# Starting the first expert's activation chain and the second expert's weight split in the attention tail, with the expert-stage buffers placed on retired attention tensors

A Trainium2 kernel in raw Bass, reviewed for correctness before it was run.

## The reference

~~~python
import numpy as np
import jax
import jax.numpy as jnp
def _softmax(x, axis=-1):
    return jax.nn.softmax(x, axis=axis)
def _gelu(x):
    return jax.nn.gelu(x, approximate=True)
def _silu(x):
    return jax.nn.silu(x)
def _sigmoid(x):
    return jax.nn.sigmoid(x)
def _layernorm(x, axis=-1, eps=1e-05):
    m = jnp.mean(x, axis=axis, keepdims=True)
    v = jnp.var(x, axis=axis, keepdims=True)
    return (x - m) / jnp.sqrt(v + eps)
def _scatter_add(tgt, idx, src, axis=0):
    return tgt.at[idx].add(src)
def _segment_sum(src, seg, n):
    return jax.ops.segment_sum(src, seg, n)
kernel_name = 'mk_prb_d1_jaxref_r8_18aa20'
def setup_inputs(seed: int=0):
    np.random.seed(seed)
    _w = jnp.asarray
    def _L0_attn_setup():
        import jax, jax.numpy as jnp
        import numpy as np
        B, T, C = (4, 128, 256)
        H, DN, DR = (16, 128, 64)
        D = DN + DR
        Q_RANK, KV_RANK = (192, 64)
        ROPE_BASE = 10000.0
        def rope_cos_sin(seq_len, dim, dtype=jnp.float32):
            inv_freq = 1.0 / ROPE_BASE ** (jnp.arange(0, dim, 2, dtype=jnp.float32) / dim)
            t = jnp.arange(seq_len, dtype=jnp.float32)
            freqs = jnp.outer(t, inv_freq)
            return (jnp.cos(freqs).astype(dtype), jnp.sin(freqs).astype(dtype))
        def apply_rope(x, cos, sin):
            x1 = x[..., 0::2]
            x2 = x[..., 1::2]
            c = cos[None, :, None, :]
            s = sin[None, :, None, :]
            o1 = x1 * c - x2 * s
            o2 = x1 * s + x2 * c
            return jnp.stack([o1, o2], axis=-1).reshape(x.shape)
        key = jax.random.key(seed)
        ks = jax.random.split(key, 9)
        def g(k, shape, scale):
            return jax.random.normal(k, shape, dtype=jnp.float32) * scale
        return {'x': g(ks[0], (B, T, C), 1.0), 'wq_down': g(ks[1], (C, Q_RANK), C ** (-0.5)), 'wq_nope': g(ks[2], (Q_RANK, H * DN), Q_RANK ** (-0.5)), 'wq_rope': g(ks[3], (Q_RANK, H * DR), Q_RANK ** (-0.5)), 'wkv_down': g(ks[4], (C, KV_RANK), C ** (-0.5)), 'wv_up': g(ks[5], (KV_RANK, H * D), KV_RANK ** (-0.5)), 'wk_nope': g(ks[6], (KV_RANK, H * DN), KV_RANK ** (-0.5)), 'wk_rope': g(ks[7], (KV_RANK, H * DR), KV_RANK ** (-0.5)), 'wo': g(ks[8], (H * D, C), (H * D) ** (-0.5))}
    _L0_attn_in = _L0_attn_setup()
    def _L0_ffn_setup():
        import jax, jax.numpy as jnp
        import numpy as np
        TOP_K = 8
        def _masked_routing(router_logits):
            T, E = router_logits.shape
            sel_w, sel_e = jax.lax.top_k(router_logits, TOP_K)
            sel_w = jax.nn.softmax(sel_w.astype(jnp.float32), axis=1)
            rows = jnp.arange(T)[:, None]
            masked = jnp.zeros((T, E), dtype=jnp.float32).at[rows, sel_e].set(sel_w)
            count = jnp.zeros((E,), dtype=jnp.int32).at[sel_e.reshape(-1)].add(1)
            return (masked, count)
        key = jax.random.key(seed)
        k1, k2, k3, k4, k5 = jax.random.split(key, 5)
        B, S, H, E, I = (1, 256, 256, 32, 96)
        return {'hidden_states': jax.random.normal(k1, (B, S, H), dtype=jnp.float32), 'gate_w': jax.random.normal(k2, (E, H), dtype=jnp.float32) * H ** (-0.5), 'w_gate_proj': jax.random.normal(k3, (E, I, H), dtype=jnp.float32) * H ** (-0.5), 'w_up_proj': jax.random.normal(k4, (E, I, H), dtype=jnp.float32) * H ** (-0.5), 'w_down_proj': jax.random.normal(k5, (E, H, I), dtype=jnp.float32) * I ** (-0.5)}
    _L0_ffn_in = _L0_ffn_setup()
    _d = {'L0_attn_x': _L0_attn_in['x'], 'L0_attn_wq_down': _L0_attn_in['wq_down'], 'L0_attn_wq_nope': _L0_attn_in['wq_nope'], 'L0_attn_wq_rope': _L0_attn_in['wq_rope'], 'L0_attn_wkv_down': _L0_attn_in['wkv_down'], 'L0_attn_wv_up': _L0_attn_in['wv_up'], 'L0_attn_wk_nope': _L0_attn_in['wk_nope'], 'L0_attn_wk_rope': _L0_attn_in['wk_rope'], 'L0_attn_wo': _L0_attn_in['wo'], 'L0_ffn_gate_w': _L0_ffn_in['gate_w'], 'L0_ffn_w_gate_proj': _L0_ffn_in['w_gate_proj'], 'L0_ffn_w_up_proj': _L0_ffn_in['w_up_proj'], 'L0_ffn_w_down_proj': _L0_ffn_in['w_down_proj']}
    _x0 = _d['L0_attn_x']
    _d['L0_attn_x'] = jax.random.normal(jax.random.fold_in(jax.random.key(seed), 1), (2, 1024, 256), dtype=_x0.dtype)
    del _x0
    return _d
def reference(L0_attn_x, L0_attn_wq_down, L0_attn_wq_nope, L0_attn_wq_rope, L0_attn_wkv_down, L0_attn_wv_up, L0_attn_wk_nope, L0_attn_wk_rope, L0_attn_wo, L0_ffn_gate_w, L0_ffn_w_gate_proj, L0_ffn_w_up_proj, L0_ffn_w_down_proj):
    def _L0_attn_ref(x, wq_down, wq_nope, wq_rope, wkv_down, wv_up, wk_nope, wk_rope, wo):
        import jax, jax.numpy as jnp
        import numpy as np
        B, T, C = (4, 128, 256)
        H, DN, DR = (16, 128, 64)
        D = DN + DR
        Q_RANK, KV_RANK = (192, 64)
        ROPE_BASE = 10000.0
        def rope_cos_sin(seq_len, dim, dtype=jnp.float32):
            inv_freq = 1.0 / ROPE_BASE ** (jnp.arange(0, dim, 2, dtype=jnp.float32) / dim)
            t = jnp.arange(seq_len, dtype=jnp.float32)
            freqs = jnp.outer(t, inv_freq)
            return (jnp.cos(freqs).astype(dtype), jnp.sin(freqs).astype(dtype))
        def apply_rope(x, cos, sin):
            x1 = x[..., 0::2]
            x2 = x[..., 1::2]
            c = cos[None, :, None, :]
            s = sin[None, :, None, :]
            o1 = x1 * c - x2 * s
            o2 = x1 * s + x2 * c
            return jnp.stack([o1, o2], axis=-1).reshape(x.shape)
        b, t, c = x.shape
        q_latent = x @ wq_down
        kv_latent = x @ wkv_down
        q_c = (q_latent @ wq_nope).reshape(b, t, H, DN)
        q_r = (q_latent @ wq_rope).reshape(b, t, H, DR)
        v = (kv_latent @ wv_up).reshape(b, t, H, D)
        k_c = (kv_latent @ wk_nope).reshape(b, t, H, DN)
        k_r = (kv_latent @ wk_rope).reshape(b, t, H, DR)
        cos, sin = rope_cos_sin(t, DR, x.dtype)
        q_r = apply_rope(q_r, cos, sin)
        k_r = apply_rope(k_r, cos, sin)
        q = jnp.concatenate([q_c, q_r], axis=-1)
        k = jnp.concatenate([k_c, k_r], axis=-1)
        scale = 1.0 / D ** 0.5
        scores = jnp.einsum('bthd,bshd->bhts', q, k) * scale
        causal = jnp.tril(jnp.ones((t, t), dtype=bool))
        scores = jnp.where(causal[None, None], scores, jnp.finfo(scores.dtype).min)
        probs = jax.nn.softmax(scores, axis=-1)
        out = jnp.einsum('bhts,bshd->bthd', probs, v).reshape(b, t, H * D)
        return out @ wo
    def _L0_ffn_ref(hidden_states, gate_w, w_gate_proj, w_up_proj, w_down_proj):
        import jax, jax.numpy as jnp
        import numpy as np
        TOP_K = 8
        def _masked_routing(router_logits):
            T, E = router_logits.shape
            sel_w, sel_e = jax.lax.top_k(router_logits, TOP_K)
            sel_w = jax.nn.softmax(sel_w.astype(jnp.float32), axis=1)
            rows = jnp.arange(T)[:, None]
            masked = jnp.zeros((T, E), dtype=jnp.float32).at[rows, sel_e].set(sel_w)
            count = jnp.zeros((E,), dtype=jnp.int32).at[sel_e.reshape(-1)].add(1)
            return (masked, count)
        B, S, H = hidden_states.shape
        x = hidden_states.reshape(-1, H)
        router_logits = x @ gate_w.T
        masked_w, _count = _masked_routing(router_logits)
        g = jnp.einsum('th,eih->tei', x, w_gate_proj)
        u = jnp.einsum('th,eih->tei', x, w_up_proj)
        h = jax.nn.silu(g) * u
        h = h * masked_w[:, :, None]
        out = jnp.einsum('tei,ehi->th', h, w_down_proj)
        return out.reshape(B, S, H)
    x = L0_attn_x
    xn = _layernorm(x, axis=-1)
    x = x + _L0_attn_ref(xn, L0_attn_wq_down, L0_attn_wq_nope, L0_attn_wq_rope, L0_attn_wkv_down, L0_attn_wv_up, L0_attn_wk_nope, L0_attn_wk_rope, L0_attn_wo) + _L0_ffn_ref(xn, L0_ffn_gate_w, L0_ffn_w_gate_proj, L0_ffn_w_up_proj, L0_ffn_w_down_proj)
    return x
_drawn_inputs = setup_inputs
def setup_inputs(seed=0):
    import zlib
    import numpy as np
    out = dict(_drawn_inputs(seed))
    spreads = {}
    factors = {}
    for name, (base, spread) in spreads.items():
        noise = np.random.default_rng([zlib.crc32(name.encode()), seed]).standard_normal(out[name].shape)
        drawn = base * np.exp(spread * noise) if base else spread * noise
        out[name] = jnp.asarray(drawn.astype(out[name].dtype))
    for name, factor in factors.items():
        out[name] = (out[name] * factor).astype(out[name].dtype)
    return out
~~~

## The kernel before

This version passed the check below.

Parts that the change does not touch are left out, as marked.

~~~python
import numpy as np
import concourse.bass as bass
import concourse.mybir as mybir
from contextlib import ExitStack
F32 = mybir.dt.float32
F32R = mybir.dt.float32r
ALU = mybir.AluOpType
ACT = mybir.ActivationFunctionType
AXX, AXXY = mybir.AxisListType.X, mybir.AxisListType.XY
B, T, C = 2, 1024, 256
N = B * T
H, DN, DR = 16, 128, 64
D = DN + DR
QR, KVR = 192, 64
E, I, TOPK = 32, 96, 8
P = 128
NT = N // P
CH = 512
NCH = N // CH
TPC = CH // P
PAIRS = H // 2
SCALE = 1.0 / D ** 0.5
EPS = 1e-5
MASKED = -float(2 ** 120)
IT = E * I // P
PAIRSWAP = [x ^ 1 for x in range(32)]
# ... lines 27 to 29 left out
def tensors(nc, ctx, specs):
    return [ctx.enter_context(nc.sbuf_tensor(name, shape, dt)) for name, shape, dt in specs]
# ... lines 32 to 39 left out
def prepare(nc, d, keep):
    ctx = ExitStack()
    with ctx:
# ... lines 43 to 49 left out
        ps_t = [[ctx.enter_context(nc.psum_tensor(f"ps_t{h}{k}", [P, CH], F32)) for k in range(2)] for h in range(2)]
        ps_l = [ctx.enter_context(nc.psum_tensor(f"ps_l{k}", [P, CH], F32)) for k in range(3)]
        ps_n = ctx.enter_context(nc.psum_tensor("ps_n", [P, CH], F32))
        sem = lambda name: ctx.enter_context(nc.semaphore(name))
# ... lines 54 to 242 left out
        def _(pe):
            pe.wait_ge(ident_loaded, 16)
            def turn(g):
                ge(pe, xT_ready, 2 * (g - 1))
                for j in range(TPC):
                    t = g * TPC + j
                    pe.wait_ge(normed, t + 1)
                    for k in range(2):
                        nc.tensor.transpose(ps_t[g % 2][k][:, j * P:(j + 1) * P], xn[:, t, k * P:(k + 1) * P], ident[:, :]).then_inc(transposed, 1)
            def latents(g):
                s = slice(g * CH, (g + 1) * CH)
# ... lines 254 to 290 left out
            pe.wait_ge(a_first_loaded, 16)
            fold_nope(nc, keep["raw_a"], ps_t[0][0]).then_inc(folded, 1)
            latents(2)
            turn(3)
# ... lines 295 to 298 left out
ROUND = 1024
UNITS = ROUND // CH
SLOTS = 3
UP_AT, DOWN_AT, TW = C, 2 * C, 3 * C
TURN_EXPERTS = SLOTS * P // I
assert TURN_EXPERTS * I == SLOTS * P and IT % SLOTS == 0
def gate_or_up(nc, keep, out, q, tokens, w0):
    whi, wlo, xhi, xlo = keep["whi"][q], keep["wlo"][q], keep["xhi"], keep["xlo"]
    for k in range(2):
# ... lines 308 to 317 left out
ROUTED = 16 * 2
TILES = T // P
PROLOGUE = ["QR0", "KR0", "QL0", "QR1", "KR1", "QL1"]
STAGE = ["QR0", "Lp", "KR0", "QL0", "QR1", "KR1", "Yp0", "Yp1", "L0", "B", "QL1", "WA", "Y0", "Y1"]
TURNS = {"QR0": "W0", "KR0": "W1", "QL0": "W2", "QR1": "W3"}
SPARE = {"Lp": 0, "QR1": 0, "W3": 0, "KR0": 1, "KR1": 1, "W1": 1}
# ... lines 324 to 336 left out
FIRST, LATER, LAST = misc_order(first=True), misc_order(), misc_order(last=True)
AFTER_FIRST = len(PROLOGUE) + len(FIRST)
BEFORE_LAST = AFTER_FIRST + len(LATER) * (PAIRS - 2)
# ... lines 340 to 372 left out
TURNS_PER_S = turns_before(TILES)
U = 2 * TILES
# ... lines 375 to 378 left out
def attend(nc, d, keep):
    ctx = ExitStack()
    with ctx:
        khi, klo, kvn = keep["khi"], keep["klo"], keep["kvn"]
        qhi, qlo = ([keep[f"q{w}0"], [ctx.enter_context(nc.sbuf_tensor(f"q{w}1{e}", [P, T], F32R)) for e in range(2)]] for w in ("hi", "lo"))
# ... lines 384 to 394 left out
        prob = [[ctx.enter_context(nc.sbuf_tensor(f"prob{par}{e}", [P, (TILES - 1 + par) * P], F32)) for e in range(2)] for par in range(2)]
        pt = [ctx.enter_context(nc.sbuf_tensor(f"pt{par}", [P, 2, TILES - 1 + par, P], F32)) for par in range(2)]
        nm, lsum, linv = tensors(nc, ctx, [("nm", [P, 2], F32), ("lsum", [P, 2, TPC, 2], F32), ("linv", [P, 2, TPC, 2], F32)])
        yacc = keep["yacc"]
        bank = lambda name: ctx.enter_context(nc.psum_tensor(name, [P, CH], F32))
# ... lines 400 to 407 left out
        sem = lambda name: ctx.enter_context(nc.semaphore(name))
# ... lines 409 to 445 left out
        def _(sp):
# ... lines 447 to 453 left out
            sp.wait_ge(rope_sum, 4 * B * PAIRS)
            sp.dma_start(keep["xtf"][:, :, :], d["xT"][:, :, 0:ROUND]).then_inc(keep["xT_loaded"], 16)
            sp.wait_ge(a_split, 4 * PAIRS)
            sp.wait_ge(rope_in, 8 * B * PAIRS)
            for q in range(2):
                sp.dma_start(keep["raw"][q], d["e"][q]).then_inc(keep["w_loaded"][q], 16)
            sp.wait_ge(w_rows, NCH)
            for r in range(N // ROUND):
                sp.dma_start(d["wT"][r * E:(r + 1) * E, :], wst[:, r * ROUND:(r + 1) * ROUND]).then_inc(w_stored, 16)
            sp.dma_start(d["wT"][N // ROUND * E:, :], wst[0:TURN_EXPERTS, 0:ROUND]).then_inc(w_stored, 16)
            sp.wait_ge(w_stored, 16 * (N // ROUND + 1))
            load_routing(sp, d, keep["routing"][0], 0, 0, keep["routing_loaded"][0])
            sp.wait_ge(keep["xT_loaded"], 16)
            for q in range(2):
                sp.wait_ge(keep["w_loaded"][q], 16)
            sp.wait_ge(keep["routing_loaded"][0], ROUTED)
        @block.tensor
        def _(pe):
# ... lines 472 to 665 left out
            values(s, 1, t - 1)
            pe.wait_ge(keep["x_lo"], 2)
            pe.wait_ge(keep["expert_lo"], 1)
            pe.wait_ge(exp_done, s * U + 2 * t + 1)
            gate_or_up(nc, keep, ps_s[0][:, 0, :], 0, slice(0, CH), 0).then_inc(keep["gate_ready"], 1)
            for g in range(2):
                turn(s, t, 1, g)
            pe.wait_ge(widened, s * 2 + 2)
            pe.wait_ge(y_added, s * 4 + 2)
            spread(ps_x).then_inc(misc_ready, 1)
            gate_or_up(nc, keep, ps_s[0][:, 1, :], 0, slice(0, CH), UP_AT).then_inc(keep["up_ready"], 1)
            values(s, 1, t)
            gate_or_up(nc, keep, ps_s[1][:, 0, :], 0, slice(CH, 2 * CH), 0).then_inc(keep["gate_ready"], 1)
            gate_or_up(nc, keep, ps_s[1][:, 1, :], 0, slice(CH, 2 * CH), UP_AT).then_inc(keep["up_ready"], 1)
            pe.wait_ge(olo_done, 2 * s + 2)
            for m, out in enumerate((ps_x, ps_t[0])):
                out_products(out, m).then_inc(misc_ready, 1)
        @block.scalar
        def _(act):
# ... lines 685 to 698 left out
            def take_turned(s, t, e, g):
# ... lines 700 to 703 left out
                nc.scalar.activation(pt[t % 2][:, e, blocks[0]:blocks[-1] + 1, :].rearrange("p j q -> p (j q)"),
                                     ps_t[0][:, 0:len(blocks) * P], ACT.Copy).then_inc(copied[0], 1)
            def widen(s, c):
                act.wait_ge(linv_done, s * 2 + c + 1)
                ge(act, on_done, s * 2 + c)
                nc.scalar.activation(rec[:, :].rearrange("p (n o) -> p n o", o=64),
                                     linv[:, c, :, :].rearrange("p t (e o) -> p (t e) o", o=1).broadcast_to([P, 2 * TPC, 64]),
                                     ACT.Copy).then_inc(widened, 1)
            def take_reciprocals(n, ps):
                act.wait_ge(misc_ready, n + 1)
                nc.scalar.activation(rec[:, :], ps[:, :], ACT.Copy).then_inc(rec_copied, 1)
            def latent_hi(i, b, c, to_b):
                act.wait_ge(misc_ready, misc(i, b, f"QL{c}") + 1)
                ps = bank_of(b, f"QL{c}")
                cs = slice(c * CH, (c + 1) * CH)
                nc.scalar.activation(qhi[to_b][1][0:64, cs], ps[0:64, :], ACT.Copy).then_inc(hi_done, 1)
                nc.scalar.activation(qhi[to_b][0][64:P, cs], ps[64:P, :], ACT.Copy).then_inc(hi_done, 1)
            def rope_hi(s, c, to_b, which=(0, 1)):
                cs = slice(c * CH, (c + 1) * CH)
                for k in which:
                    g, to = 2 * c + k, khi if k else qhi
                    act.wait_ge(rope_sum, s * 4 + g + 1)
                    nc.scalar.activation(to[to_b][0][0:64, cs], t1[0:64, g, :], ACT.Copy).then_inc(hi_done, 1)
                    nc.scalar.activation(to[to_b][1][64:P, cs], t1[64:P, g, :], ACT.Copy).then_inc(hi_done, 1)
            def out_hi(s, c, last_y):
                act.wait_ge(on_done, s * 2 + c + 1)
                if last_y is not None:
                    act.wait_ge(misc_ready, last_y + 1)
                nc.scalar.activation(ohi[:, :], on[:, :], ACT.Copy).then_inc(ohi_done, 1)
            def store_turned(i, b, g):
                act.wait_ge(misc_ready, misc(i, b, f"W{g}") + 1)
                act.wait_ge(rope_lo, 8 * B * PAIRS)
                nc.scalar.activation(wst[:, g * CH:(g + 1) * CH], bank_of(b, f"W{g}")[0:E, :], ACT.Copy).then_inc(w_rows, 1)
            def body(i):
                for b in range(B):
# ... lines 739 to 741 left out
                    for t in range(TILES):
# ... lines 743 to 781 left out
                        if not more and t in (4, 5):
                            act.wait_ge(keep["xT_loaded"], 16)
                            nc.scalar.activation(keep["xhi"][t - 4][:, 0:ROUND], keep["xtf"][:, t - 4, :], ACT.Copy).then_inc(keep["x_hi"], 1)
                        if not more and t == TPC + 2:
                            act.wait_ge(keep["w_loaded"][0], 16)
                            nc.scalar.activation(keep["whi"][0], keep["raw"][0], ACT.Copy).then_inc(keep["expert_hi"], 1)
                        if t == TILES - 1 and is_first(i) and b == 0:
                            act.wait_ge(route_step, NT + 1)
                            nc.scalar.activation(shifted[:, :, :], shifted[:, :, :], ACT.Exp).then_inc(route_exp, 1)
            latent_hi(0, None, 1, 0)
            pairs_loop(act, body)
            s, t = 2 * PAIRS - 1, TILES - 1
            take_turned(s, t, 0, 0)
            widen(s, 1)
            take_turned(s, t, 1, 0)
            take_reciprocals(BEFORE_LAST + len(LAST), ps_x)
            out_hi(s, 1, BEFORE_LAST + len(LAST) - 1)
        @block.vector
        def _(dve):
            def rope_products(i, b, name, s):
                c = int(name[2])
                g = 2 * c + (name[0] == "K")
                ps = bank_of(b, name)
                ge(dve, rope_lo, (s - 1) * 8 + 2 * g + 2)
                dve.wait_ge(misc_ready, misc(i, b, name) + 1)
                nc.vector.tensor_tensor(t1[:, g, :], ps[:, :], cosv[:, c * CH:(c + 1) * CH], ALU.mult).then_inc(rope_in, 1)
                nc.vector.stream_shuffle(sh[:, g, :], ps[:, :], PAIRSWAP).then_inc(rope_in, 1)
            def latent_low(i, b, c, s, to_b):
                ps = bank_of(b, f"QL{c}")
                cs = slice(c * CH, (c + 1) * CH)
                dve.wait_ge(hi_done, s * 12 + 6 * c + 2)
                nc.vector.tensor_tensor(qlo[to_b][1][0:64, cs], ps[0:64, :], qhi[to_b][1][0:64, cs].bitcast(F32),
                                        ALU.subtract).then_inc(latent_lo, 1)
                nc.vector.tensor_tensor(qlo[to_b][0][64:P, cs], ps[64:P, :], qhi[to_b][0][64:P, cs].bitcast(F32),
                                        ALU.subtract).then_inc(latent_lo, 1)
            def split_a(i, b, p):
                dve.wait_ge(misc_ready, misc(i, b, "WA") + 1)
                nc.vector.tensor_copy(lhi[:, :], ps_x[:, 0:256]).then_inc(a_split, 1)
                dve.wait_ge(a_split, p * 4 + 1)
                nc.vector.tensor_tensor(llo[:, :], ps_x[:, 0:256], lhi[:, :].bitcast(F32), ALU.subtract).then_inc(a_split, 1)
                ge(dve, a_loaded, p * 16)
                nc.vector.tensor_copy(rhi[:, :], raw_a[:, 640:1024]).then_inc(a_split, 1)
                dve.wait_ge(a_split, p * 4 + 3)
                nc.vector.tensor_tensor(rlo[:, :], raw_a[:, 640:1024], rhi[:, :].bitcast(F32), ALU.subtract).then_inc(a_split, 1)
            def split_b(i, b):
                dve.wait_ge(misc_ready, misc(i, b, "B") + 1)
                nc.vector.tensor_copy(bhi[:, :], ps_x[:, 0:256]).then_inc(b_split, 1)
                dve.wait_ge(b_split, i * 2 + 1)
                nc.vector.tensor_tensor(blo[:, :], ps_x[:, 0:256], bhi[:, :].bitcast(F32), ALU.subtract).then_inc(b_split, 1)
            def maximum(s, t, e):
                halves = halves_of(t)
# ... lines 833 to 837 left out
            def take_turned(s, t, e, g):
# ... lines 839 to 842 left out
                nc.vector.tensor_copy(pt[t % 2][:, e, blocks[0]:blocks[-1] + 1, :].rearrange("p j q -> p (j q)"),
                                      ps_t[1][:, 0:len(blocks) * P]).then_inc(copied[1], 1)
            def invert(s, c):
                dve.wait_ge(exp_done, s * U + (c + 1) * 2 * TPC)
                ge(dve, rec_copied, s * 2 + c - 1)
                nc.vector.reciprocal(linv[:, c, :, :], lsum[:, c, :, :]).then_inc(linv_done, 1)
            def normalise(s, c):
                dve.wait_ge(rec_copied, s * 2 + c + 1)
                dve.wait_ge(pv_done, 2 * (s * TILES + (c + 1) * TPC))
                ge(dve, olo_done, s * 2 + c)
                nc.vector.tensor_tensor(on[:, :], ps_o[:, :], rec[:, :], ALU.mult).then_inc(on_done, 1)
            def add_out(n, ps, s, b, c, m):
                dve.wait_ge(misc_ready, n + 1)
                ge(dve, y_added, s * 4 + 2 * c + m - 4)
                first = (b * T + c * CH) // P + 2 * m
                held = yacc[:, first:first + 2, :].rearrange("p t c -> p (t c)")
                nc.vector.tensor_tensor(held, held, ps[:, :], ALU.add).then_inc(y_added, 1)
            def first_keys_low():
                for e, rows in ((0, slice(0, 64)), (1, slice(64, P))):
                    dve.wait_ge(hi_done, 6)
                    nc.vector.tensor_tensor(klo[0][e][rows, 0:CH], t1[rows, 1, :], khi[0][e][rows, 0:CH].bitcast(F32),
                                            ALU.subtract).then_inc(rope_lo, 1)
            def body(i):
                for b in range(B):
# ... lines 867 to 869 left out
                    for t in range(TILES):
# ... lines 871 to 918 left out
                        if not more and t == TILES - 1:
                            dve.wait_ge(keep["expert_hi"], 1)
                            nc.vector.tensor_tensor(keep["wlo"][0], keep["raw"][0], keep["whi"][0].bitcast(F32), ALU.subtract).then_inc(keep["expert_lo"], 1)
                        if is_first(i) and b == 0 and t in (5, 6, 7):
                            route_choice(t - 5)
                        if is_first(i) and b == 1 and t == 5:
                            route_weights()
            def route_choice(part):
# ... lines 927 to 929 left out
                elif part == 1:
                    dve.wait_ge(route_step, NT)
                    nc.vector.tensor_tensor(shifted[:, :, :], logits[:, :, :], top[:, :, 0:1].broadcast_to([P, NT, E]),
                                            ALU.subtract).then_inc(route_step, 1)
                else:
                    for t in range(NT):
                        nc.vector.match_replace(rest[:, t, :], top[:, t, :], logits[:, t, :], MASKED * 64).then_inc(route_step, 1)
            def route_weights():
# ... lines 938 to 940 left out
                dve.wait_ge(route_exp, 1)
                nc.vector.tensor_tensor(rest[:, :, :], rest[:, :, :], shifted[:, :, :], ALU.mult).then_inc(route_step, 1)
                dve.wait_ge(route_step, 2 * NT + 3)
                nc.vector.tensor_reduce(out=total[:, :], in_=rest[:, :, :], axis=AXX, op=ALU.add).then_inc(route_step, 1)
# ... lines 945 to 947 left out
                nc.vector.tensor_tensor(w2[:, :, :], rest[:, :, :], total[:, :].rearrange("p (n o) -> p n o", o=1).broadcast_to([P, NT, E]),
                                        ALU.mult).then_inc(route_step, 1)
            first_keys_low()
            rope_products(0, None, "QR1", 0)
            rope_products(0, None, "KR1", 0)
            for i in range(PAIRS):
                body(i)
            s, t = 2 * PAIRS - 1, TILES - 1
            n = BEFORE_LAST + len(LAST)
            invert(s, 1)
            take_turned(s, t, 0, 1)
            take_turned(s, t, 1, 1)
            normalise(s, 1)
            dve.wait_ge(ohi_done, s * 2 + 2)
            nc.vector.tensor_tensor(olo[:, :], on[:, :], ohi[:, :].bitcast(F32), ALU.subtract).then_inc(olo_done, 1)
            for m, ps in enumerate((ps_x, ps_t[0])):
                add_out(n + 1 + m, ps, s, 1, 1, m)
        @block.gpsimd
        def _(pool):
            def rope_sum_of(s, g):
                c = g // 2
                pool.wait_ge(rope_in, s * 8 + 2 * g + 2)
                nc.gpsimd.tensor_tensor(sh[:, g, :], sh[:, g, :], sinv[:, c * CH:(c + 1) * CH], ALU.mult).then_inc(rope_sin, 1)
                pool.wait_ge(rope_sin, s * 4 + g + 1)
                nc.gpsimd.tensor_tensor(t1[:, g, :], t1[:, g, :], sh[:, g, :], ALU.add).then_inc(rope_sum, 1)
            def rope_low(s, g, to_b, before):
                c = g // 2
                cs = slice(c * CH, (c + 1) * CH)
                hi, lo = (khi, klo) if g % 2 else (qhi, qlo)
                pool.wait_ge(*before)
                if before[0] is not rope_sum:
                    pool.wait_ge(rope_sum, s * 4 + g + 1)
                pool.wait_ge(hi_done, s * 12 + 6 * c + 2 + 2 * (g % 2 + 1))
                for e, rows in ((0, slice(0, 64)), (1, slice(64, P))):
                    ge(pool, rope_lo, s * 8 + 2 * g + e)
                    nc.gpsimd.tensor_tensor(lo[to_b][e][rows, cs], t1[rows, g, :], hi[to_b][e][rows, cs].bitcast(F32),
                                            ALU.subtract).then_inc(rope_lo, 1)
                pool.wait_ge(rope_lo, s * 8 + 2 * g + 2)
            def out_low(s, c):
                pool.wait_ge(ohi_done, s * 2 + c + 1)
                nc.gpsimd.tensor_tensor(olo[:, :], on[:, :], ohi[:, :].bitcast(F32), ALU.subtract).then_inc(olo_done, 1)
            def body(i):
                for b in range(B):
# ... lines 991 to 1002 left out
                    else:
                        for k in range(2):
                            pool.wait_ge(keep["x_hi"], k + 1)
                            nc.gpsimd.tensor_tensor(keep["xlo"][k][:, 0:ROUND], keep["xtf"][:, k, :],
                                                    keep["xhi"][k][:, 0:ROUND].bitcast(F32), ALU.subtract).then_inc(keep["x_lo"], 1)
                    out_low(s, 0)
                    if more:
                        rope_low(s + 1, 1, 1 - b, (olo_done, s * 2 + 1))
                        rope_low(s + 1, 2, 1 - b, (olo_done, s * 2 + 1))
                        rope_low(s + 1, 3, 1 - b, (olo_done, s * 2 + 1))
            for g in (2, 3):
                rope_sum_of(0, g)
            for g in (2, 3):
                rope_low(0, g, 0, (rope_sum, 4))
            pairs_loop(pool, body)
def mix(nc, d, keep, out):
    ctx = ExitStack()
    with ctx:
        yacc, w2, ident = keep["yacc"], keep["w2"], keep["ident"]
        xtf, xhi, xlo = (keep[name] for name in ("xtf", "xhi", "xlo"))
        raw, whi, wlo, routing = (keep[name] for name in ("raw", "whi", "wlo", "routing"))
        for held, name, width, dt in ((raw, "raw", TW, F32), (whi, "whi", TW, F32R), (wlo, "wlo", TW, F32R),
                                      (routing, "routing", ROUND, F32)):
            for q in range(len(held), SLOTS):
                held.append(ctx.enter_context(nc.sbuf_tensor(f"{name}{q}", [P, width], dt))[:, :])
        gs, hf, hh, hl = tensors(nc, ctx, [
            ("gs", [P, 2, CH], F32), ("hf", [P, 2, CH], F32), ("hh", [P, 2, CH], F32R), ("hl", [P, 2, CH], F32R)])
        bank = lambda name: ctx.enter_context(nc.psum_tensor(name, [P, CH], F32))
        ps_g, ps_u = ([keep["ps_s"][c][:, k, :] for c in range(UNITS)] for k in range(2))
        ps_y = [[bank(f"ps_y{c}{k}") for k in range(2)] for c in range(UNITS)]
        sem = lambda name: ctx.enter_context(nc.semaphore(name))
        x_loaded, w_loaded = keep["xT_loaded"], keep["w_loaded"]
        routing_loaded = keep["routing_loaded"]
        x_hi, x_lo, expert_hi, expert_lo = (keep[n] for n in ("x_hi", "x_lo", "expert_hi", "expert_lo"))
        gate_ready, up_ready, silu_done, gated, h_done, h_hi, h_lo, down_done = (
            keep["gate_ready"], keep["up_ready"], sem("silu_done"), sem("gated"), sem("h_done"),
            sem("h_hi"), sem("h_lo"), sem("down_done"))
        y_summed, stored = sem("y_summed"), sem("stored")
        block = ctx.enter_context(nc.Block())
        UR = IT * UNITS
        ROUNDS = N // ROUND
        TR = ROUND // P
        ov = out.rearrange("(n p) c -> p n c", p=P)
        def tiles_loop(engine, body):
            body(0)
            with engine.Fori(1, IT // SLOTS) as i:
                body(i)
        @block.sync
        def _(sp):
            for q in range(2, SLOTS):
                sp.dma_start(raw[q], d["e"][q]).then_inc(w_loaded[q], 16)
            for q in range(1, SLOTS):
                load_routing(sp, d, routing[q], q, 0, routing_loaded[q])
            for r in range(ROUNDS):
                def body(i):
                    for q in range(SLOTS):
                        sp.wait_ge(expert_lo, i * SLOTS + (r * IT + q + 1))
                        sp.dma_start(raw[q], d["e"][i * SLOTS + (q + SLOTS)]).then_inc(w_loaded[q], 16)
                        if not isinstance(i, int) or r or q:
                            before = (q - 1) % SLOTS
                            sp.wait_ge(gated, i * (SLOTS * UNITS) + (r * UR + q * UNITS))
                            load_routing(sp, d, routing[before], before, i + (r * (IT // SLOTS) + (q > 0)), routing_loaded[before])
                    if isinstance(i, int) and r + 1 < ROUNDS:
                        sp.wait_ge(x_lo, 2 * (r + 1))
                        sp.dma_start(xtf[:, :, :], d["xT"][:, :, (r + 1) * ROUND:(r + 2) * ROUND]).then_inc(x_loaded, 16)
                    if isinstance(i, int) and r:
                        sp.wait_ge(y_summed, r * 4)
# ... lines 1070 to 1076 left out
            for q in range(SLOTS):
                sp.wait_ge(w_loaded[q], 16 * (1 + ROUNDS * (IT // SLOTS)))
                sp.wait_ge(routing_loaded[q], ROUTED * ((q < SLOTS - 1) + ROUNDS * (IT // SLOTS)))
        @block.tensor
        def _(pe):
            def down(r, i, q, c, first):
                pe.wait_ge(h_lo, i * (SLOTS * UNITS) + (r * UR + q * UNITS + c + 1))
                if first:
                    ge(pe, y_summed, (r - 1) * 4 + 2 * c + 2 if r else 0)
                wide = slice(DOWN_AT, DOWN_AT + C)
                for t in range(TPC):
                    tokens, to = slice(t * P, (t + 1) * P), ps_y[c][t // 2][:, (t % 2) * C:(t % 2 + 1) * C]
                    nc.tensor.matmul(to, hh[:, c, tokens], whi[q][:, wide], start=first and t % 2 == 0, stop=False, skip_group_check=True)
                    nc.tensor.matmul(to, hh[:, c, tokens], wlo[q][:, wide], start=False, stop=False, skip_group_check=True)
                    mm = nc.tensor.matmul(to, hl[:, c, tokens], whi[q][:, wide], start=False, stop=True, skip_group_check=True)
                mm.then_inc(down_done, 1)
            for r in range(ROUNDS):
                pe.wait_ge(x_lo, 2 * r + 2)
                def body(i):
                    for q in range(SLOTS):
                        for c in range(UNITS):
                            n = i * (SLOTS * UNITS) + (r * UR + q * UNITS + c)
                            tokens = slice((r * UNITS + c) * CH, (r * UNITS + c + 1) * CH)
                            if c == 0:
                                pe.wait_ge(expert_lo, i * SLOTS + (r * IT + q + 1))
                            if not (isinstance(i, int) and r == 0 and q == 0):
                                ge(pe, silu_done, n - 1)
                                gate_or_up(nc, keep, ps_g[c], q, tokens, 0).then_inc(gate_ready, 1)
                                ge(pe, h_done, n - 1)
                                gate_or_up(nc, keep, ps_u[c], q, tokens, UP_AT).then_inc(up_ready, 1)
                            if c:
                                down(r, i, q, c - 1, isinstance(i, int) and q == 0)
                            elif q:
                                down(r, i, q - 1, UNITS - 1, isinstance(i, int) and q == 1)
                            elif not isinstance(i, int):
                                down(r, i - 1, SLOTS - 1, UNITS - 1, False)
                            elif r:
                                down(r - 1, IT // SLOTS - 1, SLOTS - 1, UNITS - 1, False)
                tiles_loop(pe, body)
            down(ROUNDS - 1, IT // SLOTS - 1, SLOTS - 1, UNITS - 1, False)
        @block.scalar
        def _(act):
            def split_x(r):
                act.wait_ge(x_loaded, 16 * (r + 1))
                for k in range(2):
                    nc.scalar.activation(xhi[k][:, r * ROUND:(r + 1) * ROUND], xtf[:, k, :], ACT.Copy).then_inc(x_hi, 1)
            def split_weights(turn, q, n):
                act.wait_ge(w_loaded[q], turn * 16 + 16)
                ge(act, down_done, n * UNITS - UNITS * (SLOTS - 1))
                nc.scalar.activation(whi[q], raw[q], ACT.Copy).then_inc(expert_hi, 1)
            for r in range(ROUNDS):
                def body(i):
                    for q in range(SLOTS):
                        for c in range(UNITS):
                            n = i * (SLOTS * UNITS) + (r * UR + q * UNITS + c)
                            act.wait_ge(gate_ready, n + 1)
                            ge(act, h_done, n - 1)
                            nc.scalar.activation(gs[:, c, :], ps_g[c][:, :], ACT.Silu).then_inc(silu_done, 1)
                            if c == 0:
                                split_weights(i + (r * (IT // SLOTS) + (q == SLOTS - 1)), (q + 1) % SLOTS, i * SLOTS + (r * IT + q + 1))
                            act.wait_ge(h_done, n + 1)
                            nc.scalar.activation(hh[:, c, :], hf[:, c, :], ACT.Copy).then_inc(h_hi, 1)
                    if isinstance(i, int) and r + 1 < ROUNDS:
                        split_x(r + 1)
                tiles_loop(act, body)
        @block.vector
        def _(dve):
            def split_x(r):
                for k in range(2):
                    dve.wait_ge(x_hi, 2 * r + k + 1)
                    at = slice(r * ROUND, (r + 1) * ROUND)
                    nc.vector.tensor_tensor(xlo[k][:, at], xtf[:, k, :], xhi[k][:, at].bitcast(F32), ALU.subtract).then_inc(x_lo, 1)
            def split_weights(q, n):
                dve.wait_ge(expert_hi, n + 1)
                nc.vector.tensor_tensor(wlo[q], raw[q], whi[q].bitcast(F32), ALU.subtract).then_inc(expert_lo, 1)
            def take_sums(r, c):
                dve.wait_ge(down_done, (r + 1) * UR - (UNITS - 1 - c))
                for k in range(2):
                    at = r * TR + c * TPC + 2 * k
                    held = yacc[:, at:at + 2, :].rearrange("p t c -> p (t c)")
                    nc.vector.tensor_tensor(held, held, ps_y[c][k][:, :], ALU.add).then_inc(y_summed, 1)
            for r in range(ROUNDS):
                def body(i):
                    for q in range(SLOTS):
                        for c in range(UNITS):
                            n = i * (SLOTS * UNITS) + (r * UR + q * UNITS + c)
                            dve.wait_ge(silu_done, n + 1)
                            dve.wait_ge(routing_loaded[q], i * ROUTED + (r * (IT // SLOTS) + 1) * ROUTED)
                            nc.vector.tensor_tensor(gs[:, c, :], gs[:, c, :], routing[q][:, c * CH:(c + 1) * CH], ALU.mult).then_inc(gated, 1)
                            dve.wait_ge(gated, n + 1)
                            dve.wait_ge(up_ready, n + 1)
                            ge(dve, h_lo, n - 1)
                            nc.vector.tensor_tensor(hf[:, c, :], gs[:, c, :], ps_u[c][:, :], ALU.mult).then_inc(h_done, 1)
                            if c == 0:
                                split_weights((q + 1) % SLOTS, i * SLOTS + (r * IT + q + 1))
                            if isinstance(i, int) and r and q == 0 and c == 0:
                                take_sums(r - 1, UNITS - 1)
                    if isinstance(i, int) and r + 1 < ROUNDS:
                        split_x(r + 1)
                tiles_loop(dve, body)
                take_sums(r, 0)
                if r == ROUNDS - 1:
                    take_sums(r, UNITS - 1)
        @block.gpsimd
        def _(pool):
            for r in range(ROUNDS):
                def body(i):
                    for q in range(SLOTS):
                        for c in range(UNITS):
                            n = i * (SLOTS * UNITS) + (r * UR + q * UNITS + c)
                            pool.wait_ge(h_hi, n + 1)
                            ge(pool, down_done, n - 1)
                            nc.gpsimd.tensor_tensor(hl[:, c, :], hf[:, c, :], hh[:, c, :].bitcast(F32), ALU.subtract).then_inc(h_lo, 1)
                tiles_loop(pool, body)
def build(nc, d, out):
    ctx = ExitStack()
    with ctx:
        keep = {}
        for name, shape, dt in (("ident", [P, P], F32), ("w2", [P, NT, E], F32), ("yacc", [P, NT, C], F32),
                                ("q1hi", [P, N], F32R), ("q1lo", [P, N], F32R), ("q2", [P, N], F32R), ("kv", [P, N], F32R),
                                ("keys0", [P, 4, T], F32R), ("t1", [P, 4, CH], F32), ("xtf", [P, 2, ROUND], F32),
                                ("cosv", [P, T], F32), ("sinv", [P, T], F32), ("raw_a", [P, 1024], F32)):
            keep[name] = ctx.enter_context(nc.sbuf_tensor(name, shape, dt))
        keep["xhi"], keep["xlo"] = (keep["q1hi"], keep["q1lo"]), (keep["q2"], keep["kv"])
        keep["routing"] = [keep["sinv"][:, 0:ROUND]]
        keep["raw"] = [keep[name][:, 0:TW] for name in ("raw_a", "cosv")]
        keep["whi"], keep["wlo"] = [keep["keys0"][:, 2, 0:TW]], [keep["keys0"][:, 3, 0:TW]]
        assert T >= TW and T >= ROUND
        for name in ("xT_loaded", "x_hi", "x_lo", "expert_hi", "expert_lo", "gate_ready", "up_ready"):
            keep[name] = ctx.enter_context(nc.semaphore(name))
        keep["routing_loaded"] = [ctx.enter_context(nc.semaphore(f"routing_loaded{q}")) for q in range(SLOTS)]
        keep["w_loaded"] = [ctx.enter_context(nc.semaphore(f"w_loaded{q}")) for q in range(SLOTS)]
        with ExitStack() as inner:
            for name, shape, dt in (("kvn", [P, NT, KVR], F32), ("logits", [P, NT, E], F32),
                                    ("causal", [P, T], F32), ("raw_b", [96, 1280], F32),
                                    ("rhi", [P, 384], F32R), ("rlo", [P, 384], F32R), ("lhi", [P, 256], F32R), ("llo", [P, 256], F32R)):
                keep[name] = inner.enter_context(nc.sbuf_tensor(name, shape, dt))
            for w in ("khi", "klo"):
                keep[w] = [[keep["keys0"][:, 2 * (w == "klo") + e, :] for e in range(2)]]
                keep[w] += [[inner.enter_context(nc.sbuf_tensor(f"{w}{b}{e}", [P, T], F32R)) for e in range(2)] for b in range(1, B)]
            keep["a_split"] = inner.enter_context(nc.semaphore("a_split"))
            keep["causal_loaded"] = inner.enter_context(nc.semaphore("causal_loaded"))
            for w in ("qhi", "qlo"):
                keep[w + "0"] = [inner.enter_context(nc.sbuf_tensor(f"{w}0{e}", [P, T], F32R)) for e in range(2)]
            for name in ("misc_ready", "rope_in", "rope_sin", "rope_sum", "hi_done", "latent_lo", "rope_lo"):
                keep[name] = inner.enter_context(nc.semaphore(name))
            prepare(nc, d, keep)
            keep["ps_s"] = [ctx.enter_context(nc.psum_tensor(f"ps_s{e}", [P, 2, CH], F32)) for e in range(2)]
            attend(nc, d, keep)
        mix(nc, d, keep, out)
def laid_out(inputs):
    g = {k: np.asarray(v) for k, v in inputs.items()}
    wqd, wkvd = g["L0_attn_wq_down"], g["L0_attn_wkv_down"]
    wl = np.concatenate([wqd, wqd[:, P:], wkvd, wkvd], axis=1)
    wkg = np.concatenate([wkvd, g["L0_ffn_gate_w"].T], axis=1)
    rows = lambda w: np.ascontiguousarray(w.reshape(2, P, -1).transpose(1, 0, 2))
# ... lines 1233 to 1259 left out
    pair_rows = np.tile(np.repeat(np.arange(DR // 2), 2), 2)
# ... lines 1261 to 1269 left out
def kernel(**inputs):
# ... lines 1271 to 1274 left out
    d = {k[3:]: nc.dram_tensor(k, v.shape, mybir.dt.from_np(v.dtype), kind="ExternalInput").ap() for k, v in arrays.items()}
    d["xT"] = nc.dram_tensor("xT_scratch", [P, 2, N], F32, kind="Internal").ap()
    d["wT"] = nc.dram_tensor("wT_scratch", [N // ROUND * E + TURN_EXPERTS, ROUND], F32, kind="Internal").ap()
    out = nc.dram_tensor("out_0", [N, C], F32, kind="ExternalOutput").ap()
# ... lines 1279 to 1282 left out
~~~

## The change

The end of attention leaves ScalarE, VectorE and GpSimd with idle stretches, while the first expert's gate and up products already sit in PSUM. The change runs the Silu of both first units, the routing multiply, the up multiply and the high/low split of the first hidden block there, together with the split of the second expert's weights. To make that possible, `gs` and `hf` move onto `t1`, `hh` and `hl` onto `qhi0`, and the second weight slot onto the batch-0 keys. The mix stage skips the work already done, and TensorE opens with the second expert's gate and up products, taking the first expert's down products between them.

~~~diff
--- before.py
+++ after.py
@@ -794,9 +794,19 @@
             take_turned(s, t, 0, 0)
             widen(s, 1)
             take_turned(s, t, 1, 0)
             take_reciprocals(BEFORE_LAST + len(LAST), ps_x)
+            def silu(c):
+                act.wait_ge(keep["gate_ready"], c + 1)
+                act.wait_ge(w_stored, 16 * (N // ROUND + 1))
+                nc.scalar.activation(keep["gs"][:, c, :], ps_s[c][:, 0, :], ACT.Silu).then_inc(keep["silu_done"], 1)
+            silu(0)
             out_hi(s, 1, BEFORE_LAST + len(LAST) - 1)
+            act.wait_ge(keep["w_loaded"][1], 16)
+            nc.scalar.activation(keep["whi"][1], keep["raw"][1], ACT.Copy).then_inc(keep["expert_hi"], 1)
+            silu(1)
+            act.wait_ge(keep["h_done"], 1)
+            nc.scalar.activation(keep["hh"][:, 0, :], keep["hf"][:, 0, :], ACT.Copy).then_inc(keep["h_hi"], 1)
         @block.vector
         def _(dve):
             def rope_products(i, b, name, s):
                 c = int(name[2])
@@ -957,12 +967,21 @@
             invert(s, 1)
             take_turned(s, t, 0, 1)
             take_turned(s, t, 1, 1)
             normalise(s, 1)
+            gs, hf = keep["gs"], keep["hf"]
+            dve.wait_ge(keep["silu_done"], 1)
+            dve.wait_ge(keep["routing_loaded"][0], ROUTED)
+            nc.vector.tensor_tensor(gs[:, 0, :], gs[:, 0, :], keep["routing"][0][:, 0:CH], ALU.mult).then_inc(keep["gated"], 1)
             dve.wait_ge(ohi_done, s * 2 + 2)
             nc.vector.tensor_tensor(olo[:, :], on[:, :], ohi[:, :].bitcast(F32), ALU.subtract).then_inc(olo_done, 1)
-            for m, ps in enumerate((ps_x, ps_t[0])):
-                add_out(n + 1 + m, ps, s, 1, 1, m)
+            dve.wait_ge(keep["gated"], 1)
+            dve.wait_ge(keep["up_ready"], 1)
+            nc.vector.tensor_tensor(hf[:, 0, :], gs[:, 0, :], ps_s[0][:, 1, :], ALU.mult).then_inc(keep["h_done"], 1)
+            add_out(n + 1, ps_x, s, 1, 1, 0)
+            dve.wait_ge(keep["expert_hi"], 2)
+            nc.vector.tensor_tensor(keep["wlo"][1], keep["raw"][1], keep["whi"][1].bitcast(F32), ALU.subtract).then_inc(keep["expert_lo"], 1)
+            add_out(n + 2, ps_t[0], s, 1, 1, 1)
         @block.gpsimd
         def _(pool):
             def rope_sum_of(s, g):
                 c = g // 2
@@ -1014,8 +1033,10 @@
                 rope_sum_of(0, g)
             for g in (2, 3):
                 rope_low(0, g, 0, (rope_sum, 4))
             pairs_loop(pool, body)
+            pool.wait_ge(keep["h_hi"], 1)
+            nc.gpsimd.tensor_tensor(keep["hl"][:, 0, :], keep["hf"][:, 0, :], keep["hh"][:, 0, :].bitcast(F32), ALU.subtract).then_inc(keep["h_lo"], 1)
 def mix(nc, d, keep, out):
     ctx = ExitStack()
     with ctx:
         yacc, w2, ident = keep["yacc"], keep["w2"], keep["ident"]
@@ -1024,20 +1045,19 @@
         for held, name, width, dt in ((raw, "raw", TW, F32), (whi, "whi", TW, F32R), (wlo, "wlo", TW, F32R),
                                       (routing, "routing", ROUND, F32)):
             for q in range(len(held), SLOTS):
                 held.append(ctx.enter_context(nc.sbuf_tensor(f"{name}{q}", [P, width], dt))[:, :])
-        gs, hf, hh, hl = tensors(nc, ctx, [
-            ("gs", [P, 2, CH], F32), ("hf", [P, 2, CH], F32), ("hh", [P, 2, CH], F32R), ("hl", [P, 2, CH], F32R)])
+        gs, hf, hh, hl = (keep[name] for name in ("gs", "hf", "hh", "hl"))
         bank = lambda name: ctx.enter_context(nc.psum_tensor(name, [P, CH], F32))
         ps_g, ps_u = ([keep["ps_s"][c][:, k, :] for c in range(UNITS)] for k in range(2))
         ps_y = [[bank(f"ps_y{c}{k}") for k in range(2)] for c in range(UNITS)]
         sem = lambda name: ctx.enter_context(nc.semaphore(name))
         x_loaded, w_loaded = keep["xT_loaded"], keep["w_loaded"]
         routing_loaded = keep["routing_loaded"]
         x_hi, x_lo, expert_hi, expert_lo = (keep[n] for n in ("x_hi", "x_lo", "expert_hi", "expert_lo"))
         gate_ready, up_ready, silu_done, gated, h_done, h_hi, h_lo, down_done = (
-            keep["gate_ready"], keep["up_ready"], sem("silu_done"), sem("gated"), sem("h_done"),
-            sem("h_hi"), sem("h_lo"), sem("down_done"))
+            keep["gate_ready"], keep["up_ready"], keep["silu_done"], keep["gated"], keep["h_done"],
+            keep["h_hi"], keep["h_lo"], sem("down_done"))
         y_summed, stored = sem("y_summed"), sem("stored")
         block = ctx.enter_context(nc.Block())
         UR = IT * UNITS
         ROUNDS = N // ROUND
@@ -1098,14 +1118,20 @@
                             n = i * (SLOTS * UNITS) + (r * UR + q * UNITS + c)
                             tokens = slice((r * UNITS + c) * CH, (r * UNITS + c + 1) * CH)
                             if c == 0:
                                 pe.wait_ge(expert_lo, i * SLOTS + (r * IT + q + 1))
-                            if not (isinstance(i, int) and r == 0 and q == 0):
-                                ge(pe, silu_done, n - 1)
-                                gate_or_up(nc, keep, ps_g[c], q, tokens, 0).then_inc(gate_ready, 1)
-                                ge(pe, h_done, n - 1)
-                                gate_or_up(nc, keep, ps_u[c], q, tokens, UP_AT).then_inc(up_ready, 1)
-                            if c:
+                            opening = isinstance(i, int) and r == 0
+                            if opening and q == 0:
+                                continue
+                            ge(pe, silu_done, n - 1)
+                            gate_or_up(nc, keep, ps_g[c], q, tokens, 0).then_inc(gate_ready, 1)
+                            if opening and q == 1 and c:
+                                down(r, i, 0, 1, True)
+                            ge(pe, h_done, n - 1)
+                            gate_or_up(nc, keep, ps_u[c], q, tokens, UP_AT).then_inc(up_ready, 1)
+                            if opening and q == 1 and c == 0:
+                                down(r, i, 0, 0, True)
+                            elif c:
                                 down(r, i, q, c - 1, isinstance(i, int) and q == 0)
                             elif q:
                                 down(r, i, q - 1, UNITS - 1, isinstance(i, int) and q == 1)
                             elif not isinstance(i, int):
@@ -1128,11 +1154,15 @@
                 def body(i):
                     for q in range(SLOTS):
                         for c in range(UNITS):
                             n = i * (SLOTS * UNITS) + (r * UR + q * UNITS + c)
-                            act.wait_ge(gate_ready, n + 1)
-                            ge(act, h_done, n - 1)
-                            nc.scalar.activation(gs[:, c, :], ps_g[c][:, :], ACT.Silu).then_inc(silu_done, 1)
+                            opening = isinstance(i, int) and r == 0 and q == 0
+                            if opening and c == 0:
+                                continue
+                            if not opening:
+                                act.wait_ge(gate_ready, n + 1)
+                                ge(act, h_done, n - 1)
+                                nc.scalar.activation(gs[:, c, :], ps_g[c][:, :], ACT.Silu).then_inc(silu_done, 1)
                             if c == 0:
                                 split_weights(i + (r * (IT // SLOTS) + (q == SLOTS - 1)), (q + 1) % SLOTS, i * SLOTS + (r * IT + q + 1))
                             act.wait_ge(h_done, n + 1)
                             nc.scalar.activation(hh[:, c, :], hf[:, c, :], ACT.Copy).then_inc(h_hi, 1)
@@ -1159,8 +1189,10 @@
                 def body(i):
                     for q in range(SLOTS):
                         for c in range(UNITS):
                             n = i * (SLOTS * UNITS) + (r * UR + q * UNITS + c)
+                            if isinstance(i, int) and r == 0 and n == 0:
+                                continue
                             dve.wait_ge(silu_done, n + 1)
                             dve.wait_ge(routing_loaded[q], i * ROUTED + (r * (IT // SLOTS) + 1) * ROUTED)
                             nc.vector.tensor_tensor(gs[:, c, :], gs[:, c, :], routing[q][:, c * CH:(c + 1) * CH], ALU.mult).then_inc(gated, 1)
                             dve.wait_ge(gated, n + 1)
@@ -1183,8 +1215,10 @@
                 def body(i):
                     for q in range(SLOTS):
                         for c in range(UNITS):
                             n = i * (SLOTS * UNITS) + (r * UR + q * UNITS + c)
+                            if isinstance(i, int) and n == 0:
+                                continue
                             pool.wait_ge(h_hi, n + 1)
                             ge(pool, down_done, n - 1)
                             nc.gpsimd.tensor_tensor(hl[:, c, :], hf[:, c, :], hh[:, c, :].bitcast(F32), ALU.subtract).then_inc(h_lo, 1)
                 tiles_loop(pool, body)
@@ -1199,11 +1233,15 @@
             keep[name] = ctx.enter_context(nc.sbuf_tensor(name, shape, dt))
         keep["xhi"], keep["xlo"] = (keep["q1hi"], keep["q1lo"]), (keep["q2"], keep["kv"])
         keep["routing"] = [keep["sinv"][:, 0:ROUND]]
         keep["raw"] = [keep[name][:, 0:TW] for name in ("raw_a", "cosv")]
-        keep["whi"], keep["wlo"] = [keep["keys0"][:, 2, 0:TW]], [keep["keys0"][:, 3, 0:TW]]
+        keep["whi"] = [keep["keys0"][:, 2, 0:TW], keep["keys0"][:, 0, 0:TW]]
+        keep["wlo"] = [keep["keys0"][:, 3, 0:TW], keep["keys0"][:, 1, 0:TW]]
+        keep["gs"], keep["hf"] = keep["t1"][:, 0:2, :], keep["t1"][:, 2:4, :]
+        keep["qhi0"] = [ctx.enter_context(nc.sbuf_tensor(f"qhi0{e}", [P, T], F32R)) for e in range(2)]
+        keep["hh"], keep["hl"] = (keep["qhi0"][e][:, :].rearrange("p (c n) -> p c n", c=2) for e in range(2))
         assert T >= TW and T >= ROUND
-        for name in ("xT_loaded", "x_hi", "x_lo", "expert_hi", "expert_lo", "gate_ready", "up_ready"):
+        for name in ("xT_loaded", "x_hi", "x_lo", "expert_hi", "expert_lo", "gate_ready", "up_ready", "silu_done", "gated", "h_done", "h_hi", "h_lo"):
             keep[name] = ctx.enter_context(nc.semaphore(name))
         keep["routing_loaded"] = [ctx.enter_context(nc.semaphore(f"routing_loaded{q}")) for q in range(SLOTS)]
         keep["w_loaded"] = [ctx.enter_context(nc.semaphore(f"w_loaded{q}")) for q in range(SLOTS)]
         with ExitStack() as inner:
@@ -1215,10 +1253,9 @@
                 keep[w] = [[keep["keys0"][:, 2 * (w == "klo") + e, :] for e in range(2)]]
                 keep[w] += [[inner.enter_context(nc.sbuf_tensor(f"{w}{b}{e}", [P, T], F32R)) for e in range(2)] for b in range(1, B)]
             keep["a_split"] = inner.enter_context(nc.semaphore("a_split"))
             keep["causal_loaded"] = inner.enter_context(nc.semaphore("causal_loaded"))
-            for w in ("qhi", "qlo"):
-                keep[w + "0"] = [inner.enter_context(nc.sbuf_tensor(f"{w}0{e}", [P, T], F32R)) for e in range(2)]
+            keep["qlo0"] = [inner.enter_context(nc.sbuf_tensor(f"qlo0{e}", [P, T], F32R)) for e in range(2)]
             for name in ("misc_ready", "rope_in", "rope_sin", "rope_sum", "hi_done", "latent_lo", "rope_lo"):
                 keep[name] = inner.enter_context(nc.semaphore(name))
             prepare(nc, d, keep)
             keep["ps_s"] = [ctx.enter_context(nc.psum_tensor(f"ps_s{e}", [P, 2, CH], F32)) for e in range(2)]
~~~

## The check

The check is the build for the chip, then a run in the instruction-level simulator with its race detector on. The run must end, and the outputs must be finite and agree with the reference within bounds. The ways it can end:

A. it passes
B. a data race: two accesses to the same memory (SBUF, PSUM or DRAM) that nothing orders, a PSUM bank conflict among them
C. a semaphore race: a wait that different increments can meet, or an increment or clear that is not ordered with a wait and can change what the wait sees
D. deadlock or hang: instructions wait on each other for ever, whether the build finds the cycle, the simulator stops, or the run times out
E. NaN or inf turns up in an output or on the way
F. wrong values: finite, but they differ from the reference by more than the check allows
G. a read of memory that was never written or still holds another tile's data, or an access out of bounds
H. the build refuses the kernel: no space, an operand or instruction that the hardware rules do not allow, or a check of the builder such as low-precision accumulation
I. the chip stops the program with an error

## The review, before the run

**Aliases in the attention tail.**
- `gs` and `hf` lie on `t1`. `store_turned` waits `rope_lo` at `8 * B * PAIRS` before writing `wst`, so all rope readers are finished. `silu` waits `w_stored` at 48, which is the total of the three DMAs. VectorE inherits this through `silu_done`. Safe if `wst` is the alias of `t1` that these waits suggest.
- `whi[1]` and `wlo[1]` lie on `keys0[:, 0]` and `keys0[:, 1]`, the batch-0 high keys. TensorE last reads them in step 14, and ScalarE has consumed step-15 scores by then. Safe.
- `hh` and `hl` lie on `qhi0`, also batch 0 and last read in step 14. `hl` is written after `h_hi`. Safe.
- Space: `qhi0` only moves to the outer stack, and mix no longer allocates four 4 KiB tensors. Safe.

**Tail order.** ScalarE runs spread copy, `silu(0)`, `out_hi`, `whi[1]`, `silu(1)`, then `hh`. VectorE runs normalise, `gated`, `olo`, `h_done`, `add_out`, `wlo[1]`, `add_out`. TensorE needs only `olo_done`. There is no cycle. Gate and up sit in separate banks of `ps_s`.

**Counts entering mix.** `gate_ready` 2, `up_ready` 2, `silu_done` 2, `gated` 1, `h_done` 1, `h_hi` 1, `h_lo` 1, `expert_hi` 2 and `expert_lo` 2. Each skip removes exactly the matching increments. The `routing[0]` reload waits `gated` at 2, and `raw[1]` waits `expert_lo` at 2. The down sequence is still units 0, 1, 2 and so on, so `down_done` counts hold. The `first` flags land once on each `ps_y[c]`.

**Reuse of `hh` (least trusted).** ScalarE writes `hh[:, c, :]` after only `act.wait_ge(h_done, n + 1)`. It has no `down_done` wait, unlike GpSimd, which guards `hl` with `ge(pool, down_done, n - 1)`. The protection was indirect. `h_done` n+1 needs `up_ready` n+1, and TensorE used to issue down(n-2) before up(n). In the old opening, down(0) ran at n=1, before up(2).

The new opening issues TensorE work in this order:

- gate(2), up(2), down(0)
- gate(3), down(1), up(3), down(2)

For n=3, down(1) precedes up(3), so `hh[:, 1, :]` is protected. For n=2, down(0) sits behind up(2) through `if opening and q == 1 and c == 0: down(r, i, 0, 0, True)`.

The n=2 write of `hh[:, 0, :]` has these predecessors:
- ScalarE waits `gate_ready` 3 and `h_done` 1. The weight split waits `w_loaded[2]`, and its `ge(act, down_done, ...)` value is 2·2 − 2·2 = 0.
- It then waits `h_done` 3. VectorE reaches that through `silu_done` 3, `routing_loaded[1]`, `gated` 3, `up_ready` 3 and `h_lo` 1.
- `up_ready` 3 comes from up(2), which precedes down(0) on TensorE. `h_lo` 1 came from the attention tail.

None of these follows down(0). Its matmuls still take `hh[:, 0, tokens]` as an operand, in four token slices, while ScalarE may overwrite the whole 512 columns with unit 2. The block boundary does not help, because both accesses are inside mix. ScalarE's wait for `w_loaded[2]` may delay the write enough for the numbers to come out right on one run, but it orders nothing. As the Trainium skill's architecture page says, the engines run in parallel and synchronize only through semaphores.

GpSimd's `hl[:, 0, :]` write at n=2 waits `down_done` 1, so it is safe. `ps_g` and `ps_u` reuse is guarded by `silu_done` and `h_done`. `hf` reuse is guarded by `h_lo`. Later trips and round 1 keep the old order.

**Numerics.** The arithmetic is unchanged.

Chances: A 10%, B 81%, C 2%, D 2%, E 1%, F 2%, G 1%, H 1%, I 0%.

Forecast: B

## The result

The version failed with a data race.

~~~text
RaceCondition: Single-core race (core 0)
WRITE(qhi00) without proper synchronization with prior op READ(qhi00) which is PE instruction #4558, but this WRITE is only synchronized with PE instructions through #4556.
Prior Instruction I-6790 :  PE Matmult out=[dt.float32@ps_y00_set:[[512, 128], [1, 256]]] in=[dt.float32r@keys0_set+3584:[[4096, 128], [1, 256]], dt.float32r@qhi00_set:[[1024, 128], [1, 128]]] start_tensor_calc=False stop_tensor_calc=False tile_size=(128, 128) tile_position=(0, 0) 
Current Instruction I-7489 : ACT Activation wait:S[h_done]>=3 out=[dt.float32r@qhi00_set:[[1024, 128], [1, 512]]] in=[dt.float32@t1_set+1024:[[2048, 128], [1, 512]], 0, 1, 0] func=ActivationFunctionType.Copy  update:S[h_hi]++1
~~~

## The repair

A later version passed the same check. Against the failing version:

~~~diff
--- before.py
+++ after.py
@@ -1159,18 +1159,20 @@
                             if opening and c == 0:
                                 continue
                             if not opening:
                                 act.wait_ge(gate_ready, n + 1)
                                 ge(act, h_done, n - 1)
                                 nc.scalar.activation(gs[:, c, :], ps_g[c][:, :], ACT.Silu).then_inc(silu_done, 1)
                             if c == 0:
                                 split_weights(i + (r * (IT // SLOTS) + (q == SLOTS - 1)), (q + 1) % SLOTS, i * SLOTS + (r * IT + q + 1))
                             act.wait_ge(h_done, n + 1)
+                            if isinstance(i, int) and r == 0 and q == 1:
+                                act.wait_ge(down_done, c + 1)
                             nc.scalar.activation(hh[:, c, :], hf[:, c, :], ACT.Copy).then_inc(h_hi, 1)
                     if isinstance(i, int) and r + 1 < ROUNDS:
                         split_x(r + 1)
                 tiles_loop(act, body)
         @block.vector
         def _(dve):
             def split_x(r):
                 for k in range(2):
                     dve.wait_ge(x_hi, 2 * r + k + 1)
~~~

## Why

**The access pair.** The tool names a ScalarE `Copy` waiting `S[h_done]>=3` that writes 512 columns from the start of `qhi00` and reads `t1_set+1024`.
- After the change `hh` is a view of `qhi0` and `hf` is `keep["t1"][:, 2:4, :]`, whose first element sits at column 2 · 512 = 1024.
- The instruction is therefore `nc.scalar.activation(hh[:, c, :], hf[:, c, :], ACT.Copy)` with c = 0. `act.wait_ge(h_done, n + 1)` with value 3 gives n = 2, which is round 0, q = 1, in `body(0)`.

The prior operation reads the first 128 columns of `qhi00` and writes `ps_y00`. Its other operand is `keys0_set+3584` = 3 · 1024 + 512, which is `keys0[:, 3]` at `DOWN_AT`, so `wlo[0]`. It is the second matmul of the first token slice in `down(r, i, 0, 0, True)`, the down product of unit 0.

**Why nothing orders them.** ScalarE has no wait on `down_done` there (the one in `split_weights` is 2·2 − 2·2 = 0). The order used to come from TensorE's program order.
- VectorE's `h_done` 3 needs `up_ready` 3.
- Before the change TensorE issued down(0) at n = 1, before up(2), so `up_ready` 3 implied that unit 0 had been consumed.

The change skips n = 0 and n = 1 on TensorE with `if opening and q == 0:` / `continue`. It then issues gate(2), up(2), down(0), gate(3), down(1), up(3), down(2).

`up_ready` 3 now comes before down(0). The other links into n = 2 do not follow down(0) either: `silu_done` 3 comes from gate(2), and `h_lo` 1 comes from the attention tail. On TensorE the overwrite of `hh[:, 0, :]` is ordered after the work through up(2) and after nothing later. The message agrees: the write is synchronized with TensorE through #4556, and the matmul is #4558.

The fault reaches one trip only.
- For n = 3, down(1) precedes up(3), which feeds `h_done` 4.
- For n = 4, down(2) precedes up(4), and the later trips keep that pattern.

**The repair.** The lines are `if isinstance(i, int) and r == 0 and q == 1:` and `act.wait_ge(down_done, c + 1)`.

At c = 0 they wait for `down_done` 1. That is raised by `mm.then_inc(down_done, 1)` on the last matmul of down(0), after its last read of `hh[:, 0, :]`. This restores a real dependency, so it is a cure and not a way to quiet the checker.

At c = 1 the wait for 2 repeats an order that down(1) before up(3) already gave; only the c = 0 case closes the reported race. It adds no cycle: down(0) needs up(2) before it on TensorE and `h_lo` 1 from the tail, and down(1) needs `h_lo` 2, which follows ScalarE's n = 1 copy. Nothing else differs in the repair.

**Not settled.** The message does not show why #4558 is reported and not the first matmul of the slice, which reads the same columns. Whether the run would have given wrong numbers with the checker off is not shown.

## On a chip

It could do harm: ScalarE may replace unit 0's `hh` columns with unit 2's while down(0) is still reading them, which would put wrong sums into the first tokens' outputs. This rests on the code's missing wait and on the Trainium skill's architecture overview, which says that engines run in parallel and that unsynchronised access to one memory is a real hazard; whether the timing would lose the race on a chip is not run.

## The review in hindsight

The forecast was right, and the review named the very access pair that the tool reported: the n = 2 write of `hh[:, 0, :]` against down(0).

The deciding step was noticing that ScalarE's copy into `hh` had no `down_done` wait while GpSimd's write of `hl` had one. The review then asked what had protected `hh` until now. Listing TensorE's new issue order for the opening showed that up(2) had moved ahead of down(0), and each predecessor of the write was checked against that order.

It also separated n = 3 correctly, where down(1) still precedes up(3). The repair guards both values of c; the review's count explains why only c = 0 needed it.

The remark that the wait for `w_loaded[2]` might delay the write enough for correct numbers is a guess about timing that no run supports, but the forecast did not depend on it.

## What to carry to other kernels

When a change reorders instructions on one engine, look for buffers whose reuse was protected only because that engine issued the last read before some other signal. Write out the old and new issue order for the first trips, and for each overwrite check that the semaphore it waits on is raised after the last read. When two buffers are consumed by the same step, as `hh` and `hl` are by `down` here, and only one overwrite waits for the consumer, the other may rest on an indirect order that the change can remove.
